# Copying the correlation from PSUM to SBUF before top-k selection, with updated semaphore counts in the attention phase and a new layout for the quantised hidden tile in the feed-forward phase

A Trainium2 kernel in raw Bass, reviewed for correctness before it was run.

## The reference

~~~python
import numpy as np
import jax
import jax.numpy as jnp
def _softmax(x, axis=-1):
    return jax.nn.softmax(x, axis=axis)
def _gelu(x):
    return jax.nn.gelu(x, approximate=True)
def _silu(x):
    return jax.nn.silu(x)
def _sigmoid(x):
    return jax.nn.sigmoid(x)
def _layernorm(x, axis=-1, eps=1e-05):
    m = jnp.mean(x, axis=axis, keepdims=True)
    v = jnp.var(x, axis=axis, keepdims=True)
    return (x - m) / jnp.sqrt(v + eps)
def _scatter_add(tgt, idx, src, axis=0):
    return tgt.at[idx].add(src)
def _segment_sum(src, seg, n):
    return jax.ops.segment_sum(src, seg, n)
kernel_name = 'mk_flamingo_gated_d1_seqx_r4_ea8c8d'
def setup_inputs(seed: int=0):
    np.random.seed(seed)
    _w = jnp.asarray
    def _rec_inputs():
        import jax
        import jax.numpy as jnp
        _rk = jax.random.key(seed)
        x = -0.000125 + 0.9999 * jax.random.normal(jax.random.fold_in(_rk, 1), (8, 256, 1024), jnp.float32)
        _lenS = 256 - jax.random.randint(jax.random.fold_in(_rk, 7), (8,), 0, max(1, 256 // 4) + 1, jnp.int32)
        _lenS2 = 256 - jax.random.randint(jax.random.fold_in(_rk, 8), (8,), 0, max(1, 256 // 4) + 1, jnp.int32)
        _ctx_4096P = jax.random.normal(jax.random.fold_in(_rk, 11), (8, 16, 1024), jnp.float32)
        _ctx_4096c = jax.random.dirichlet(jax.random.fold_in(_rk, 511), 0.3 * jnp.ones((16,), jnp.float32), (8, 256))
        _ctx_4096t = jnp.einsum('bsk,bkd->bsd', _ctx_4096c, _ctx_4096P)
        _ctx_4096t = _ctx_4096t * jax.lax.rsqrt(jnp.mean(jnp.square(_ctx_4096t)) + 1e-12) * 0.953939
        ctx_4096 = -1.52775e-05 + 0.999936 * (_ctx_4096t + 0.3 * jax.random.normal(jax.random.fold_in(_rk, 611), (8, 256, 1024), jnp.float32))
        _g = jax.random.normal(jax.random.fold_in(_rk, 9001), (2, 1), jnp.float32)
        _g = jnp.sign(_g) * jnp.maximum(jnp.abs(_g), 1.0) + (_g == 0) * 1.0
        g_xattn = _g[0]
        g_ffn = _g[1]
        return (x, ctx_4096, g_xattn, g_ffn)
    x, ctx_4096, g_xattn, g_ffn = _rec_inputs()
    def _L0_xattn_setup():
        import jax, jax.numpy as jnp
        import numpy as np
        H = 8
        C = 2
        def _autocorrelation(Q, K, V):
            B, L, D = Q.shape
            d = D // H
            q = Q.reshape(B, L, H, d).transpose(0, 2, 1, 3)
            k = K.reshape(B, L, H, d).transpose(0, 2, 1, 3)
            v = V.reshape(B, L, H, d).transpose(0, 2, 1, 3)
            qf = jnp.fft.fft(q, axis=2)
            kf = jnp.fft.fft(k, axis=2)
            corr = jnp.fft.ifft(qf * jnp.conj(kf), axis=2).real
            topk = int(C * np.log(L))
            w, idx = jax.lax.top_k(corr.transpose(0, 1, 3, 2), topk)
            w = jax.nn.softmax(w, axis=-1)
            pos = jnp.arange(L)[:, None]
            out = jnp.zeros_like(v)
            for i in range(topk):
                g = jnp.minimum(idx[:, :, None, :, i] + pos, L - 1)
                out = out + w[:, :, None, :, i] * jnp.take_along_axis(v, g, axis=2)
            return out.transpose(0, 2, 1, 3).reshape(B, L, D)
        key = jax.random.key(seed)
        k1, k2, k3 = jax.random.split(key, 3)
        B, L, D = (16, 128, 1024)
        Q = jax.random.normal(k1, (B, L, D), dtype=jnp.float32)
        K = jax.random.normal(k2, (B, L, D), dtype=jnp.float32)
        V = jax.random.normal(k3, (B, L, D), dtype=jnp.float32)
        return {'Q': Q, 'K': K, 'V': V}
    _L0_xattn_all = _L0_xattn_setup()
    _L0_xattn_in = {k: v for k, v in _L0_xattn_all.items() if k in ()}
    del _L0_xattn_all
    def _L0_ffn_setup():
        import jax, jax.numpy as jnp
        import numpy as np
        EPS = 1e-06
        QMAX = 127.0
        def _quant_act(x):
            s = jnp.max(jnp.abs(x), axis=-1, keepdims=True) / QMAX
            s = jnp.maximum(s, 1e-08)
            q = jnp.clip(jnp.round(x / s), -QMAX, QMAX)
            return (q, s)
        def _quant_w(W):
            ws = jnp.max(jnp.abs(W), axis=1, keepdims=True) / QMAX
            ws = jnp.maximum(ws, 1e-08)
            Wq = jnp.clip(jnp.round(W / ws), -QMAX, QMAX)
            return (Wq, ws)
        key = jax.random.key(seed)
        k1, k2, k3, k4, k5 = jax.random.split(key, 5)
        B, S, D, I = (4, 512, 1024, 2752)
        return {'hidden_states': jax.random.normal(k1, (B, S, D), dtype=jnp.float32), 'rmsnorm_weight': jax.random.uniform(k2, (D,), dtype=jnp.float32), 'Wg': jax.random.normal(k3, (I, D), dtype=jnp.float32) * 0.02, 'Wu': jax.random.normal(k4, (I, D), dtype=jnp.float32) * 0.02, 'Wd': jax.random.normal(k5, (D, I), dtype=jnp.float32) * 0.02}
    _L0_ffn_all = _L0_ffn_setup()
    _L0_ffn_in = {k: v for k, v in _L0_ffn_all.items() if k in ('rmsnorm_weight', 'Wg', 'Wu', 'Wd')}
    del _L0_ffn_all
    return {'x': x, 'ctx_4096': ctx_4096, 'g_xattn': g_xattn, 'g_ffn': g_ffn, 'L0_ffn_rmsnorm_weight': _L0_ffn_in['rmsnorm_weight'], 'L0_ffn_Wg': _L0_ffn_in['Wg'], 'L0_ffn_Wu': _L0_ffn_in['Wu'], 'L0_ffn_Wd': _L0_ffn_in['Wd']}
def reference(x, ctx_4096, g_xattn, g_ffn, L0_ffn_rmsnorm_weight, L0_ffn_Wg, L0_ffn_Wu, L0_ffn_Wd):
    import jax
    import jax.numpy as jnp
    def _L0_xattn_ref(Q, K, V):
        import jax, jax.numpy as jnp
        import numpy as np
        H = 8
        C = 2
        def _autocorrelation(Q, K, V):
            B, L, D = Q.shape
            d = D // H
            q = Q.reshape(B, L, H, d).transpose(0, 2, 1, 3)
            k = K.reshape(B, L, H, d).transpose(0, 2, 1, 3)
            v = V.reshape(B, L, H, d).transpose(0, 2, 1, 3)
            qf = jnp.fft.fft(q, axis=2)
            kf = jnp.fft.fft(k, axis=2)
            corr = jnp.fft.ifft(qf * jnp.conj(kf), axis=2).real
            topk = int(C * np.log(L))
            w, idx = jax.lax.top_k(corr.transpose(0, 1, 3, 2), topk)
            w = jax.nn.softmax(w, axis=-1)
            pos = jnp.arange(L)[:, None]
            out = jnp.zeros_like(v)
            for i in range(topk):
                g = jnp.minimum(idx[:, :, None, :, i] + pos, L - 1)
                out = out + w[:, :, None, :, i] * jnp.take_along_axis(v, g, axis=2)
            return out.transpose(0, 2, 1, 3).reshape(B, L, D)
        return _autocorrelation(Q, K, V)
    def _L0_ffn_ref(hidden_states, rmsnorm_weight, Wg, Wu, Wd):
        import jax, jax.numpy as jnp
        import numpy as np
        EPS = 1e-06
        QMAX = 127.0
        def _quant_act(x):
            s = jnp.max(jnp.abs(x), axis=-1, keepdims=True) / QMAX
            s = jnp.maximum(s, 1e-08)
            q = jnp.clip(jnp.round(x / s), -QMAX, QMAX)
            return (q, s)
        def _quant_w(W):
            ws = jnp.max(jnp.abs(W), axis=1, keepdims=True) / QMAX
            ws = jnp.maximum(ws, 1e-08)
            Wq = jnp.clip(jnp.round(W / ws), -QMAX, QMAX)
            return (Wq, ws)
        B, S, D = hidden_states.shape
        x = hidden_states.reshape(B * S, D)
        x = x * jax.lax.rsqrt(jnp.mean(x * x, axis=-1, keepdims=True) + EPS)
        x = x * rmsnorm_weight
        q, s = _quant_act(x)
        Wgq, wsg = _quant_w(Wg)
        Wuq, wsu = _quant_w(Wu)
        gate = jnp.einsum('td,id->ti', q, Wgq) * s * wsg.T
        up = jnp.einsum('td,id->ti', q, Wuq) * s * wsu.T
        h = jax.nn.silu(gate) * up
        q2, s2 = _quant_act(h)
        Wdq, wsd = _quant_w(Wd)
        out = jnp.einsum('ti,di->td', q2, Wdq) * s2 * wsd.T
        return out.reshape(B, S, D)
    x = x + jnp.tanh(g_xattn[0]) * _L0_xattn_ref(_layernorm(x, axis=-1), ctx_4096, ctx_4096)
    x = x + jnp.tanh(g_ffn[0]) * _L0_ffn_ref(_layernorm(x, axis=-1), L0_ffn_rmsnorm_weight, L0_ffn_Wg, L0_ffn_Wu, L0_ffn_Wd)
    return x
_drawn_inputs = setup_inputs
def setup_inputs(seed=0):
    import zlib
    import numpy as np
    out = dict(_drawn_inputs(seed))
    spreads = {}
    factors = {}
    for name, (base, spread) in spreads.items():
        noise = np.random.default_rng([zlib.crc32(name.encode()), seed]).standard_normal(out[name].shape)
        drawn = base * np.exp(spread * noise) if base else spread * noise
        out[name] = jnp.asarray(drawn.astype(out[name].dtype))
    for name, factor in factors.items():
        out[name] = (out[name] * factor).astype(out[name].dtype)
    return out
~~~

## The kernel before

This version failed with a data race:

~~~text
PsumBankConflict: PSUM bank conflict (core 0): DVE READ(corr) and the earlier PE WRITE(corr) both use PSUM bank 4, partitions 0-31, and nothing orders them: the earlier instruction is PE instruction #18 and engine DVE is only synchronized with PE instructions through #14. Two engines may not access one 2048-byte PSUM bank within the same 32-partition quadrant at the same time, reads included and whether or not their bytes overlap (here partitions 0-127 on PE and 0-127 on DVE): the bank is one single-ported RAM per partition and the hardware does not arbitrate. On trn2 the NEFF runs to completion and NRT reports TRAINIUM_NC_ERROR_TYPE_PSUM_COLLISION (NRT_EXEC_COMPLETED_WITH_ERR, code 1004), a colliding read can return corrupted data and a colliding Activation or DVE write is mostly dropped; measured for every pairing of a PE write, an Activation read or write and a DVE read or write in one block, clean across quadrants and across banks. Order the two with a semaphore wait, or put them on different banks. (neuron-cc's scheduler fences such pairs, in a pass concourse does not run; Tile serializes the accesses to each PSUM bank.)
Prior Instruction I-1271 :  PE Matmult out=[dt.float32@corr_set+256:[[1024, 128], [1, 256]]] in=[dt.float32@const_set+1792:[[2816, 128], [1, 256]], dt.float32@PT_set+1664:[[2048, 128], [1, 128]]] start_tensor_calc=False stop_tensor_calc=True tile_size=(128, 128) tile_position=(0, 0)  update:S[corr_done]++1
[cut]
~~~

Parts that the change does not touch are left out, as marked.

~~~python
import math
from contextlib import ExitStack
import concourse.bass as bass
from concourse import mybir
from concourse.alu_op_type import AluOpType as ALU
F32 = mybir.dt.float32
BF16 = mybir.dt.bfloat16
ACT = mybir.ActivationFunctionType
AX_X = mybir.AxisListType.X
P = 128
HALF = 512
HEADS = HALF // P
MAGIC = 1.5 * 2.0 ** 23
QMAX = 127.0
TAKEN = -3.0e38
LN_EPS = 1e-5
RMS_EPS = 1e-6
STEP_USES = 22
RING = 4
C_FWD = 0
C_FWDU = 4 * P
C_INV = 8 * P
C_AGG = C_INV + 4 * 256
C_SUM = C_AGG + 4 * P
C_IDENT = C_SUM + P
C_END = C_IDENT + P
def dft_constants():
    import numpy as np
    L = 2 * P
# ... lines 30 to 70 left out
def attention_and_weights(nc, sems, io, scratch):
    B, L, D = io["x"].shape
    I = io["wg"].shape[0]
    UNITS = 2 * B
    TOPK = int(2 * math.log(L))
    PER, ROWS = row_tiles(I, B)
    NK = D // P
    NI = -(-I // P)
    WD_HALF = NI // 2
    WD_GROUPS = [(0, 4), (4, 8), (8, 11)]
    assert L == 2 * P and D == 2 * HALF and len(ROWS) == 3 and NI == 22 and 8 < TOPK < 16
    ctx = ExitStack()
    with ctx:
        def sb(name, shape, dt=F32):
            return ctx.enter_context(nc.sbuf_tensor(name, shape, dt))
        def sem(name):
            return sems.enter_context(nc.semaphore(name))
# ... lines 88 to 93 left out
        mv = sb("mv", [P, 2, 2])
        veps = sb("veps", [P, 2])
        minus_half = sb("minus_half", [P, 2])
        rstd = sb("rstd", [P, 2])
        nmr = sb("nmr", [P, 2])
        qn = sb("qn", [P, 2, HALF])
        qf = sb("qf", [P, 2, HALF])
        kf = sb("kf", [P, 2, HALF])
        QS = sb("QS", [P, 2, HALF])
        KS = [sb(f"KS{h}", [P, 2, 2, HALF]) for h in range(2)]
        US = [sb(f"US{h}", [P, 2, 2, HALF]) for h in range(2)]
        PT = sb("PT", [P, 2, 2, HALF])
        M1 = sb("M1", [P, HEADS, 8])
        M2 = sb("M2", [P, HEADS, 8])
        nmax = sb("nmax", [P, HEADS])
        Z = sb("Z", [P, HEADS])
        rz = sb("rz", [P, HEADS])
        R = sb("R", [P, HEADS, L])
        W = sb("W", [P, HEADS, L])
        dg = sb("dg", [P, HEADS, P])
        WT = sb("WT", [P, 2, HALF])
        WS = sb("WS", [P, 2, 2, HALF])
        S0 = sb("S0", [P, 2, 2, HALF])
        S1 = sb("S1", [P, 2, 2, HALF])
        T0 = sb("T0", [P, 2, 2, HALF])
# ... lines 119 to 130 left out
        bank = [ctx.enter_context(nc.psum_tensor(f"bank{i}", [P, 512], F32)) for i in range(RING)]
        corr = ctx.enter_context(nc.psum_tensor("corr", [P, HEADS, L], F32))
        agg = [ctx.enter_context(nc.psum_tensor(f"agg{i}", [P, HALF], F32)) for i in range(2)]
# ... lines 134 to 148 left out
        bn_done = sem("bn_done")
        mv_done = sem("mv_done")
        veps_done = sem("veps_done")
        rstd_done = sem("rstd_done")
        ln_done = sem("ln_done")
        qn_done = sem("qn_done")
        fold_done = sem("fold_done")
        u_done = sem("u_done")
        ring_full = sem("ring_full")
        ring_free = sem("ring_free")
        prod_done = sem("prod_done")
        corr_done = sem("corr_done")
        top8_done = sem("top8_done")
        nmax_done = sem("nmax_done")
        rep8_done = sem("rep8_done")
        top16_done = sem("top16_done")
        pad_done = sem("pad_done")
        rep16_done = sem("rep16_done")
        exp_done = sem("exp_done")
        mask_done = sem("mask_done")
        rz_done = sem("rz_done")
        dg_done = sem("dg_done")
        aggp_done = sem("aggp_done")
        add_done = sem("add_done")
        agg_done = sem("agg_done")
# ... lines 174 to 182 left out
        def fwd(j):
            return const[:, C_FWD + j * P:C_FWD + (j + 1) * P]
        def fwdu(j):
            return const[:, C_FWDU + j * P:C_FWDU + (j + 1) * P]
        def inv(j):
            return const[:, C_INV + j * L:C_INV + (j + 1) * L]
        def agg_inv(j):
            return const[:, C_AGG + j * P:C_AGG + (j + 1) * P]
        class Step:
            def __init__(self, s, h, batch, front=True, back=True):
# ... lines 193 to 198 left out
                self.static = isinstance(s, int)
            def use(self, kind, i):
                n = self.at[kind] + i
                return self.first_use + n, bank[(self.first_bank + n) % RING]
# ... lines 203 to 222 left out
        def _(sp):
# ... lines 224 to 235 left out
            for q in steps(sp):
# ... lines 237 to 271 left out
                if q.front:
                    sp.wait_ge(ring_free, q.use("tw", 5)[0] + 1)
                    sp.sem_inc(held, 1)
                    sp.dma_start(wT_gu_d[h][batch], stage[:, :, :]).then_inc(stage_out, 16)
# ... lines 276 to 283 left out
        def _(pool):
            def row_rstd(batch):
                pool.wait_ge(veps_done, batch + 1)
                pool.tensor_tensor(rstd[:, :], veps[:, :], minus_half[:, :], ALU.pow).then_inc(rstd_done, 1)
            def fold(s, h, batch):
                pool.wait_ge(ctx_in[h], 16 * (batch + 1))
                pool.wait_ge(u_done, s)
                pool.tensor_tensor(kf[:, 0, :], ck[h][:, 0, :], ck[h][:, 1, :], ALU.add).then_inc(fold_done, 1)
                pool.tensor_tensor(kf[:, 1, :], ck[h][:, 0, :], ck[h][:, 1, :], ALU.subtract).then_inc(fold_done, 1)
                pool.wait_ge(qn_done, 2 * (s + 1))
                pool.tensor_tensor(qf[:, 0, :], qn[:, 0, :], qn[:, 1, :], ALU.add).then_inc(fold_done, 1)
                pool.tensor_tensor(qf[:, 1, :], qn[:, 0, :], qn[:, 1, :], ALU.subtract).then_inc(fold_done, 1)
            pool.memset(minus_half[:, :], -0.5).then_inc(set_up, 1)
            pool.memset(magic[:, :], MAGIC).then_inc(set_up, 1)
            pool.memset(am[:, :], 0.0).then_inc(set_up, 1)
            pool.memset(wdq[:, I:NI * P], 0.0).then_inc(set_up, 1)
            pool.wait_ge(set_up, 4)
            row_rstd(0)
            fold(0, 0, 0)
            for q in steps(pool):
                s, h, batch = q.s, q.h, q.batch
                if h == 1 and q.more_fronts():
                    row_rstd(batch + 1)
                if q.back:
                    for k in range(2):
                        pool.wait_ge(aggp_done, 6 * (s - 1) + 2 * k + 2)
                        pool.tensor_tensor(S0[:, k], S0[:, k], S1[:, k], ALU.add).then_inc(add_done, 1)
                if q.front and q.more_fronts():
                    fold(s + 1, 1 - h, batch if h == 0 else batch + 1)
        @block.scalar
        def _(act):
            def normalise(s, h, batch):
                act.wait_ge(ln_done, batch + 1)
                act.wait_ge(fold_done, 4 * s)
                for t in range(2):
                    act.activation(qn[:, t, :], xl[:, t, h * HALF:(h + 1) * HALF], ACT.Identity,
                                   bias=nmr[:, t:t + 1], scale=rstd[:, t:t + 1]).then_inc(qn_done, 1)
            def empty(q, kind, i, out, src=None):
                n, b = q.use(kind, i)
                act.wait_ge(ring_full, n + 1)
                act.activation(out, b[:, :] if src is None else src(b), ACT.Copy).then_inc(ring_free, 1)
            def empty_weights(q, g):
                if g == 0:
# ... lines 327 to 336 left out
            act.wait_ge(const_in, 16)
            act.activation(identb[:, :], ident, ACT.Copy).then_inc(ident_done, 1)
            act.wait_ge(gx_in, 16)
            act.activation(gt[:, :], gx[:, :], ACT.Tanh).then_inc(gate_done, 1)
            act.wait_ge(set_up, 4)
            normalise(0, 0, 0)
            for q in steps(act):
                s, h, batch = q.s, q.h, q.batch
                if q.front:
# ... lines 346 to 348 left out
                    if q.back:
                        act.wait_ge(aggp_done, 6 * (s - 1))
                    for i in range(4):
                        empty(q, "fwd", 2 + i, KS[h][:, i // 2, i % 2, :])
                    for i in range(4):
                        empty(q, "fwd", 6 + i, US[h][:, i // 2, i % 2, :])
                if q.back:
                    for i in range(2):
                        empty(q, "wt", i, WT[:, i, :])
                    act.wait_ge(aggp_done, 6 * (s - 1))
                    for i in range(4):
                        empty(q, "wfwd", i, WS[:, i // 2, i % 2, :])
                if q.front:
                    act.wait_ge(rw_done, s + 1)
                    for k, (o, n) in enumerate(ROWS):
                        act.activation(wrow[k][0:n, :], wrow[k][0:n, :], ACT.Identity,
                                       bias=magic[0:n, :], scale=rw[0:n, k:k + 1]).then_inc(y_done, 1)
                    if h == 0:
                        act.activation(wd[:, :], wd[:, :], ACT.Identity,
                                       bias=magic[:, :], scale=rw[:, 3:4]).then_inc(yd_done, 1)
                    if q.more_fronts():
                        normalise(s + 1, 1 - h, batch if h == 0 else batch + 1)
                    empty_weights(q, 0)
                    act.wait_ge(nmax_done, s + 1)
                    for n in range(HEADS):
                        act.activation(W[:, n, :], corr[:, n, :], ACT.Exp,
                                       bias=nmax[:, n:n + 1]).then_inc(exp_done, 1)
                    for g in range(1, 6):
                        empty_weights(q, g)
        @block.vector
        def _(dve):
            def row_stats(batch):
                dve.wait_ge(x_in, 16 * (batch + 1))
                for t in range(2):
                    for c in range(2):
                        dve.bn_stats(bn[:, t, c, :], xl[:, t, c * HALF:(c + 1) * HALF]).then_inc(bn_done, 1)
                dve.wait_ge(bn_done, 4 * (batch + 1))
                dve.sem_inc(held, 1)
                for t in range(2):
                    dve.bn_aggr(mv[:, t, :], bn[:, t, :, :]).then_inc(mv_done, 1)
                dve.wait_ge(mv_done, 2 * (batch + 1))
                dve.tensor_scalar(veps[:, :], mv[:, :, 1], LN_EPS, None, ALU.add).then_inc(veps_done, 1)
                dve.wait_ge(rstd_done, batch + 1)
                dve.scalar_tensor_tensor(out=nmr[:, :], in0=mv[:, :, 0], scalar=-1.0, in1=rstd[:, :],
                                         op0=ALU.mult, op1=ALU.mult).then_inc(ln_done, 1)
            row_stats(0)
            dve.wait_ge(set_up, 4)
            dve.wait_ge(const_in, 16)
            for q in steps(dve):
                s, h, batch = q.s, q.h, q.batch
                if q.front:
                    if q.back:
                        dve.wait_ge(corr_done, HEADS * s)
                    for k in range(2):
                        dve.wait_ge(ring_free, q.use("fwd", 3 + 2 * k)[0] + 1)
                        dve.tensor_tensor(PT[:, k], QS[:, :, :], KS[h][:, k], ALU.mult).then_inc(prod_done, 1)
                    seen = 7 * batch + (4 if h == 1 else 0)
                    for k, (o, n) in enumerate(ROWS):
                        dve.wait_ge(w_in[k], 16 * (s + 1))
                        dve.tensor_reduce(am[0:n, k:k + 1], wrow[k][0:n, :], AX_X, ALU.max,
                                          apply_absolute_value=True).then_inc(am_done, 1)
                    n = 3
                    if h == 0:
                        n = 4
                        dve.wait_ge(wd_in, 16 * (batch + 1))
                        dve.tensor_reduce(am[:, 3:4], wd[:, :], AX_X, ALU.max,
                                          apply_absolute_value=True).then_inc(am_done, 1)
                    dve.wait_ge(ws_out[h], (64 - 16 * h) * batch)
                    dve.wait_ge(am_done, seen + n)
                    dve.tensor_scalar(ws[h][:, 0:n], am[:, 0:n], 1.0 / QMAX, 1e-8, ALU.mult, ALU.max).then_inc(ws_done, 1)
                    dve.wait_ge(ws_done, s + 1)
                    dve.reciprocal(rw[:, 0:n], ws[h][:, 0:n]).then_inc(rw_done, 1)
                    if h == 1 and q.more_fronts():
                        row_stats(batch + 1)
                if q.back:
                    hb = 1 - h
                    dve.wait_ge(agg_done, 2 * (s - 1))
                    for out, spec, half in ((S0, KS, 0), (S1, US, 1), (T0, US, 0)):
                        if half == 0:
                            dve.wait_ge(ring_free, q.use("wfwd", 1)[0] + 1)
                        else:
                            dve.wait_ge(ring_free, q.use("wfwd", 3)[0] + 1)
                        for k in range(2):
                            dve.tensor_tensor(out[:, k], spec[hb][:, k], WS[:, half], ALU.mult).then_inc(aggp_done, 1)
                if q.front:
                    dve.wait_ge(y_done, 3 * (s + 1))
                    for k, (o, n) in enumerate(ROWS):
                        dve.tensor_scalar(wq[k][0:n, :], wrow[k][0:n, :], MAGIC, None, ALU.subtract).then_inc(wq_done, 1)
                    if h == 0:
                        dve.wait_ge(yd_done, batch + 1)
                        dve.tensor_scalar(wdq[:, 0:I], wd[:, :], MAGIC, None, ALU.subtract).then_inc(wdq_done, 1)
                    for n in range(HEADS):
                        dve.wait_ge(corr_done, HEADS * s + n + 1)
                        dve.sem_inc(held, 1)
                        dve.max(M1[:, n, :], corr[:, n, :]).then_inc(top8_done, 1)
                    dve.wait_ge(top8_done, HEADS * (s + 1))
                    dve.tensor_scalar(nmax[:, :], M1[:, :, 0], -1.0, None, ALU.mult).then_inc(nmax_done, 1)
                    for n in range(HEADS):
                        dve.match_replace(R[:, n, :], M1[:, n, :], corr[:, n, :], TAKEN).then_inc(rep8_done, 1)
                    for n in range(HEADS):
                        dve.wait_ge(rep8_done, HEADS * s + n + 1)
                        dve.sem_inc(held, 1)
                        dve.max(M2[:, n, :], R[:, n, :]).then_inc(top16_done, 1)
                    dve.wait_ge(top16_done, HEADS * (s + 1))
                    dve.memset(M2[:, :, TOPK - 8:8], TAKEN).then_inc(pad_done, 1)
                    dve.wait_ge(pad_done, s + 1)
                    dve.sem_inc(held, 1)
                    for n in range(HEADS):
                        dve.match_replace(R[:, n, :], M2[:, n, :], R[:, n, :], TAKEN).then_inc(rep16_done, 1)
                    for n in range(HEADS):
                        dve.wait_ge(rep16_done, HEADS * s + n + 1)
                        dve.wait_ge(exp_done, HEADS * s + n + 1)
                        dve.scalar_tensor_tensor(out=W[:, n, :], in0=R[:, n, :], scalar=-1.0e38, in1=W[:, n, :],
                                                 op0=ALU.is_lt, op1=ALU.mult,
                                                 accum_out=Z[:, n:n + 1]).then_inc(mask_done, 1)
                    dve.wait_ge(mask_done, HEADS * (s + 1))
                    dve.reciprocal(rz[:, :], Z[:, :]).then_inc(rz_done, 1)
                    dve.wait_ge(rz_done, s + 1)
                    for n in range(HEADS):
                        dve.tensor_scalar(dg[:, n, :], ident, rz[:, n:n + 1], None, ALU.mult).then_inc(dg_done, 1)
                if q.back:
                    dve.wait_ge(gate_done, 1)
# ... lines 471 to 476 left out
        def _(pe):
# ... lines 478 to 482 left out
            def transpose_weights(q, g):
# ... lines 484 to 492 left out
                else:
                    a, e = WD_GROUPS[g - 3]
                    for k in range(a, e):
                        c = h * WD_HALF + k
                        mm = pe.transpose(b[:, k - a, :], wdq[:, c * P:(c + 1) * P], identb[:, :])
                mm.then_inc(ring_full, 1)
            pe.wait_ge(set_up, 4)
            pe.wait_ge(ident_done, 1)
            for q in steps(pe):
                s, h, batch = q.s, q.h, q.batch
                if q.front:
# ... lines 504 to 509 left out
                    for i in range(4):
                        pe.matmul(ring(q, "fwd", 6 + i)[:, :], fwdu(i), ck[h][:, 1, :],
                                  start=True, stop=True).then_inc(ring_full, 1)
                    pe.wait_ge(ring_full, q.use("fwd", 9)[0] + 1)
                    pe.nop().then_inc(u_done, 1)
                if q.back:
                    pe.wait_ge(dg_done, HEADS * s)
                    for half in range(2):
                        b = ring(q, "wt", half)
                        for n in range(HEADS):
                            mm = pe.matmul(b[:, n * P:(n + 1) * P], W[:, n, half * P:(half + 1) * P], dg[:, n, :],
                                           start=True, stop=True)
                        mm.then_inc(ring_full, 1)
                    for i in range(4):
                        if i % 2 == 0:
                            pe.wait_ge(ring_free, q.use("wt", i // 2)[0] + 1)
                        pe.matmul(ring(q, "wfwd", i)[:, :], fwd(i % 2), WT[:, i // 2, :],
                                  start=True, stop=True).then_inc(ring_full, 1)
                if q.front:
                    pe.wait_ge(prod_done, 2 * (s + 1))
                    pe.wait_ge(rep8_done, HEADS * s)
                    pe.wait_ge(exp_done, HEADS * s)
                    for n in range(HEADS):
                        for j in range(4):
                            mm = pe.matmul(corr[:, n, :], PT[:, j // 2, j % 2, n * P:(n + 1) * P], inv(j),
                                           start=(j == 0), stop=(j == 3))
                        mm.then_inc(corr_done, 1)
                    transpose_weights(q, 0)
                if q.back:
                    pe.wait_ge(add_done, 2 * s)
                    pe.wait_ge(x1_done, 2 * (s - 1))
                    for j in range(4):
                        mm = pe.matmul(agg[0][:, :], agg_inv(j), S0[:, j // 2, j % 2, :], start=(j == 0), stop=(j == 3))
                    mm.then_inc(agg_done, 1)
                if q.front:
                    transpose_weights(q, 1)
                if q.back:
                    pe.wait_ge(aggp_done, 6 * s)
                    for j in range(4):
                        pe.matmul(agg[1][:, :], agg_inv(j), T0[:, j // 2, j % 2, :], start=(j == 0), stop=False)
# ... lines 550 to 554 left out
def feed_forward(nc, sems, io, scratch, out):
    B, L, D = io["x"].shape
    I = io["wg"].shape[0]
    NK = D // P
    NI = -(-I // P)
    LAST = I - (NI - 1) * P
    PER, _ = row_tiles(I, B)
    ctx = ExitStack()
    with ctx:
        def sb(name, shape, dt=F32):
            return ctx.enter_context(nc.sbuf_tensor(name, shape, dt))
        def sem(name):
            return sems.enter_context(nc.semaphore("f_" + name))
# ... lines 568 to 611 left out
        bank = [ctx.enter_context(nc.psum_tensor(f"gu{i}", [P, 2, L], F32)) for i in range(RING)]
        down = [ctx.enter_context(nc.psum_tensor(f"down{i}", [P, HALF], F32)) for i in range(3)]
        misc = ctx.enter_context(nc.psum_tensor("misc", [P, 512], F32))
        DOWN_BANK = (0, 1, 2, 1)
# ... lines 616 to 633 left out
        si_done = sem("si_done")
        hid_done = sem("hid_done")
        abs_done = sem("abs_done")
        mx_done = sem("mx_done")
        scaled_done = sem("scaled_done")
        magic_done = sem("magic_done")
        q2_done = sem("q2_done")
        s2raw_done = sem("s2raw_done")
        s2_done = sem("s2_done")
        rs2_done = sem("rs2_done")
        rr_done = sem("rr_done")
        s2g_done = sem("s2g_done")
        dgr_done = sem("dgr_done")
        down_full = sem("down_full")
        down_scaled = sem("down_scaled")
        y_done = sem("y_done")
        x1_d = scratch["x1"].rearrange("b (t p) d -> b t p d", p=P)
        out_d = out.rearrange("b (t p) d -> b t p d", p=P)
        def rows(i):
            return P if i < NI - 1 else LAST
        def q2(par, i):
            return hid[par][:, i, :].bitcast(BF16)[:, 0:L]
        class Step:
            def __init__(self, b, par, hidden=True, down=True, more=True):
                self.b, self.par, self.hidden, self.down, self.more = b, par, hidden, down, more
                self.first_bank = 2 * par
            def use(self, i):
                return NI * self.b + i, bank[(self.first_bank + i) % RING]
        def steps(eng):
            yield Step(0, 0, down=False)
            with eng.Fori(0, (B - 2) // 2) as k:
                yield Step(2 * k + 1, 1)
                yield Step(2 * k + 2, 0)
            yield Step(B - 1, 1, more=False)
            yield Step(B, 0, hidden=False, more=False)
        def misc_use(b, n):
            if n < 3:
                return n if isinstance(b, int) and b == 0 else 5 * b - 2 + n
            return 5 * b + n if isinstance(b, int) and b == B - 1 else 5 * b + n + 3
        PREP_AT = {3: 0, 11: 1}
        block = ctx.enter_context(nc.Block())
        @block.sync
        def _(sp):
            def load_x(b, t):
                if not (isinstance(b, int) and b == 0 and t == 0):
                    sp.wait_ge(prep["q"], 2 * b + t)
                    sp.sem_inc(held, 1)
# ... lines 681 to 712 left out
        @block.gpsimd
        def _(pool):
            pool.memset(minus_half, -0.5).then_inc(set_up, 1)
            pool.memset(magic, MAGIC).then_inc(set_up, 1)
            pool.memset(ones[:, :], 1.0).then_inc(set_up, 1)
            pool.wait_ge(set_up, 3)
            def roots(n):
                pool.wait_ge(prep["veps"], n + 1)
                pool.tensor_tensor(rstd, veps, minus_half, ALU.pow).then_inc(prep["rstd"], 1)
                pool.wait_ge(prep["ms2"], n + 1)
                pool.tensor_tensor(r2, ms2, minus_half, ALU.pow).then_inc(prep["r2"], 1)
            roots(0)
            roots(1)
# ... lines 726 to 730 left out
        def _(act):
# ... lines 732 to 734 left out
            def empty_misc(b, n, out, src):
                act.wait_ge(misc_full, misc_use(b, n) + 1)
                act.activation(out, src, ACT.Copy).then_inc(misc_free, 1)
            def empty_input(b, par):
                for t in range(2):
# ... lines 740 to 742 left out
            def magnitude(q, i):
                n = rows(i)
                use, bk = q.use(i)
                act.wait_ge(hid_done, use + 1)
                act.activation(bk[0:n, 0, :], hid[q.par][0:n, i, :], ACT.Abs).then_inc(abs_done, 1)
            act.wait_ge(const_in, 48)
            act.activation(identb[:, :], identf[:, :], ACT.Copy).then_inc(ident_done, 1)
            act.activation(gt, gf, ACT.Tanh).then_inc(gate_done, 1)
            act.wait_ge(set_up, 3)
# ... lines 752 to 778 left out
        def _(dve):
# ... lines 780 to 782 left out
            def prepare(n, t, par):
# ... lines 784 to 788 left out
                link(dve.bn_aggr(mv, bn), prep["mv"], n + 1)
                dve.tensor_scalar(veps, mv[:, 1:2], LN_EPS, None, ALU.add).then_inc(prep["veps"], 1)
                link(dve.scalar_tensor_tensor(out=xin[:, :], in0=xin[:, :], scalar=mv[:, 0:1], in1=wn[:, :],
                                              op0=ALU.subtract, op1=ALU.mult), prep["u"], n + 1)
                dve.tensor_reduce(amx, xin[:, :], AX_X, ALU.max, apply_absolute_value=True).then_inc(prep["amx"], 1)
                dve.wait_ge(prep["rstd"], n + 1)
                link(dve.scalar_tensor_tensor(out=ms, in0=mv[:, 1:2], scalar=rstd, in1=rstd,
                                              op0=ALU.mult, op1=ALU.mult), prep["ms"], n + 1)
                dve.tensor_scalar(ms2, ms, RMS_EPS, None, ALU.add).then_inc(prep["ms2"], 1)
                dve.wait_ge(prep["r2"], n + 1)
                link(dve.tensor_tensor(a_, rstd, r2, ALU.mult), prep["a"], n + 1)
# ... lines 800 to 804 left out
                dve.tensor_tensor(sc, a_, rs, ALU.mult).then_inc(prep["sc"], 1)
                dve.tensor_scalar(dg[:, t, :], identf[:, :], s, None, ALU.mult).then_inc(dgs_done, 1)
            def round_input(n, t):
                dve.wait_ge(prep["y"], n + 1)
                dve.tensor_scalar(qrow[:, t, :], xin[:, :], MAGIC, None, ALU.subtract).then_inc(prep["q"], 1)
            def hidden(q, i):
                b, par, n = q.b, q.par, rows(i)
                use, bk = q.use(i)
                dve.wait_ge(si_done, use + 1)
                t = hid[par][0:n, i, :]
                dve.scalar_tensor_tensor(out=t, in0=bk[0:n, 1, :], scalar=wsu[0:n, i:i + 1], in1=gs[i % 2][0:n, :],
                                         op0=ALU.mult, op1=ALU.mult).then_inc(hid_done, 1)
            def running_max(q, i):
                n = rows(i)
                use, bk = q.use(i)
                dve.wait_ge(abs_done, use + 1)
                if i == 0:
                    dve.tensor_copy(mx[:, :], bk[:, 0, :]).then_inc(mx_done, 1)
                else:
                    dve.wait_ge(mx_done, use)
                    dve.tensor_tensor(mx[0:n, :], bk[0:n, 0, :], mx[0:n, :], ALU.max).then_inc(mx_done, 1)
            def scale_hidden(b, par, i):
                n = rows(i)
                t = hid[par][0:n, i, :]
                dve.tensor_tensor(t, t, rb[0:n, :], ALU.mult).then_inc(scaled_done, 1)
            def take_magic_off(b, par, i):
                n = rows(i)
                dve.wait_ge(magic_done, NI * b + i + 1)
                dve.tensor_scalar(q2(par, i)[0:n, :], hid[par][0:n, i, :], MAGIC, None, ALU.subtract).then_inc(q2_done, 1)
            dve.wait_ge(const_in, 48)
            dve.wait_ge(set_up, 3)
            for t in range(2):
                prepare(t, t, 0)
                round_input(t, t)
            dve.wait_ge(scale_in, 64)
            for q in steps(dve):
                b, par = q.b, q.par
                if q.down:
                    dve.wait_ge(misc_free, misc_use(b - 1, 4) + 1)
                if q.hidden:
                    dve.wait_ge(misc_free, misc_use(b, 2) + 1)
                for i in range(NI + 2):
                    if q.hidden and i < NI:
                        n = rows(i)
                        use, bk = q.use(i)
                        dve.wait_ge(gu_full, use + 1)
                        dve.tensor_tensor(gs[i % 2][0:n, :], bk[0:n, 0, :], sbc[par][0:n, :], ALU.mult).then_inc(gs_done, 1)
                    if q.down and i < NI:
                        scale_hidden(b - 1, 1 - par, i)
                    if q.hidden and 0 < i <= NI:
                        hidden(q, i - 1)
                    if q.hidden and i > 1:
                        running_max(q, i - 2)
                    if q.down and 0 < i <= NI:
                        take_magic_off(b - 1, 1 - par, i - 1)
                    if q.more and i in PREP_AT:
                        prepare(2 * (b + 1) + PREP_AT[i], PREP_AT[i], 1 - par)
                    if q.more and i - 3 in PREP_AT:
                        round_input(2 * (b + 1) + PREP_AT[i - 3], PREP_AT[i - 3])
                if q.hidden:
                    s = scol[par]
                    dve.wait_ge(misc_full, misc_use(b, 3) + 1)
                    link(dve.tensor_reduce(hm, misc[:, 0:L].rearrange("p (t k) -> p t k", t=2), AX_X, ALU.max),
                         misc_free, misc_use(b, 3) + 1)
                    link(dve.tensor_tensor(s2raw, hm, s, ALU.mult), s2raw_done, b + 1)
                    link(dve.tensor_scalar(s2, s2raw, 1.0 / QMAX, 1e-8, ALU.mult, ALU.max), s2_done, b + 1)
                    link(dve.reciprocal(rs2, s2), rs2_done, b + 1)
                    link(dve.tensor_tensor(rr, rs2, s, ALU.mult), rr_done, b + 1)
                    for t in range(2):
                        dve.tensor_scalar(dg[:, t, :], identf[:, :], rr[:, t:t + 1], None, ALU.mult).then_inc(dgr_done, 1)
                    dve.wait_ge(gate_done, 1)
                    link(dve.tensor_scalar(s2g[par], s2, gt, None, ALU.mult), s2g_done, b + 1)
                if q.down:
                    dve.wait_ge(wd_in, 32)
                    for quarter in range(4):
# ... lines 880 to 886 left out
                        if c == 0:
                            dve.wait_ge(res_in, 16 * (2 * (b - 1) + t + 1))
                        dve.tensor_tensor(res[:, cols], bk[:, :], res[:, cols], ALU.add).then_inc(y_done, 1)
        @block.tensor
        def _(pe):
            def misc_wait(b, n):
                u = misc_use(b, n)
                if not (isinstance(u, int) and u == 0):
                    pe.wait_ge(misc_free, u)
            def input_transposed(b):
                for t in range(2):
                    pe.wait_ge(prep["q"], 2 * b + t + 1)
                    misc_wait(b, t)
                    for k in range(NK):
                        mm = pe.transpose(misc[:, :].bitcast(BF16)[:, k * P:(k + 1) * P],
                                          qrow[:, t, k * P:(k + 1) * P], identb[:, :])
                    mm.then_inc(misc_full, 1)
                pe.wait_ge(dgs_done, 2 * (b + 1))
                misc_wait(b, 2)
                pe.matmul(misc[:, 0:L], ones[:, :], dg[:, :, :], start=True, stop=True).then_inc(misc_full, 1)
            def down_project(b, quarter, par):
                t, c = quarter // 2, quarter % 2
                pe.wait_ge(y_done, 4 * b if quarter < 3 else 4 * b + 2)
                bk = down[DOWN_BANK[quarter]]
                for i in range(NI):
                    if quarter == 0:
                        pe.wait_ge(q2_done, NI * b + i + 1)
                    n = rows(i)
                    mm = pe.matmul(bk[:, :], q2(par, i)[0:n, t * P:(t + 1) * P],
                                   wdT[0:n, i, c * HALF:(c + 1) * HALF], start=(i == 0), stop=(i == NI - 1))
                mm.then_inc(down_full, 1)
            pe.wait_ge(const_in, 48)
            pe.wait_ge(set_up, 3)
            pe.wait_ge(ident_done, 1)
            input_transposed(0)
            for q in steps(pe):
                b, par = q.b, q.par
                if q.hidden:
                    pe.wait_ge(misc_free, misc_use(b, 1) + 1)
                    for i in range(NI):
                        n = rows(i)
                        if isinstance(b, int) and b == 0:
                            pe.wait_ge(gu_in[(i * P + n - 1) // PER], 32)
                        use, bk = q.use(i)
                        if not (isinstance(b, int) and b == 0 and i < RING):
                            pe.wait_ge(mx_done, use + 1 - RING)
                        for j, wT in enumerate((wgT, wuT)):
                            for k in range(NK):
                                mm = pe.matmul(bk[0:n, j, :], wT[:, k, i * P:i * P + n], qT[:, k, :],
                                               start=(k == 0), stop=(k == NK - 1))
                        mm.then_inc(gu_full, 1)
                if q.more:
                    input_transposed(b + 1)
                if q.hidden:
                    pe.wait_ge(mx_done, NI * (b + 1))
                    misc_wait(b, 3)
                    for t in range(2):
                        mm = pe.transpose(misc[:, t * P:(t + 1) * P], mx[:, t * P:(t + 1) * P], identf[:, :])
                    mm.then_inc(misc_full, 1)
                if q.down:
                    pe.wait_ge(wd_in, 32)
# ... lines 948 to 955 left out
def program(nc, io, out):
    B, L, D = io["x"].shape
    I = io["wg"].shape[0]
    def internal(name, shape, dt=F32):
        return nc.dram_tensor(name, shape, dt, kind="Internal").ap()
# ... lines 961 to 969 left out
INPUTS = {"x": "x", "ctx": "ctx_4096", "g_x": "g_xattn", "g_f": "g_ffn", "w_rms": "L0_ffn_rmsnorm_weight",
          "wg": "L0_ffn_Wg", "wu": "L0_ffn_Wu", "wd": "L0_ffn_Wd"}
def kernel(**inputs):
# ... lines 973 to 978 left out
    io = {k[3:]: nc.dram_tensor(k, a.shape, mybir.dt.from_np(a.dtype), kind="ExternalInput").ap()
          for k, a in arrays.items()}
    out = nc.dram_tensor("out", inputs["x"].shape, F32, kind="ExternalOutput").ap()
# ... lines 982 to 985 left out
~~~

## The change

The kernel computes FFT-style autocorrelation attention and an int8-style gated feed-forward layer with hand-placed semaphores. In this version ScalarE copies each finished PSUM bank of `corr`, two heads at a time, into a new SBUF tile `CR`. The top-k and exponential work then reads only SBUF, and TensorE may refill `corr` as soon as the copies are done. The GpSimd wait for the `S0 + S1` sums is re-indexed, a wait protects the two alternating `gs` tiles, and the bf16 hidden values are stored separately inside each 128-token half of their fp32 tile.

~~~diff
--- before.py
+++ after.py
@@ -102,8 +102,9 @@
         QS = sb("QS", [P, 2, HALF])
         KS = [sb(f"KS{h}", [P, 2, 2, HALF]) for h in range(2)]
         US = [sb(f"US{h}", [P, 2, 2, HALF]) for h in range(2)]
         PT = sb("PT", [P, 2, 2, HALF])
+        CR = sb("CR", [P, HEADS, L])
         M1 = sb("M1", [P, HEADS, 8])
         M2 = sb("M2", [P, HEADS, 8])
         nmax = sb("nmax", [P, HEADS])
         Z = sb("Z", [P, HEADS])
@@ -157,8 +158,9 @@
         ring_full = sem("ring_full")
         ring_free = sem("ring_free")
         prod_done = sem("prod_done")
         corr_done = sem("corr_done")
+        cr_done = sem("cr_done")
         top8_done = sem("top8_done")
         nmax_done = sem("nmax_done")
         rep8_done = sem("rep8_done")
         top16_done = sem("top16_done")
@@ -305,9 +307,9 @@
                 if h == 1 and q.more_fronts():
                     row_rstd(batch + 1)
                 if q.back:
                     for k in range(2):
-                        pool.wait_ge(aggp_done, 6 * (s - 1) + 2 * k + 2)
+                        pool.wait_ge(aggp_done, 6 * (s - 1) + k + 3)
                         pool.tensor_tensor(S0[:, k], S0[:, k], S1[:, k], ALU.add).then_inc(add_done, 1)
                 if q.front and q.more_fronts():
                     fold(s + 1, 1 - h, batch if h == 0 else batch + 1)
         @block.scalar
@@ -367,12 +369,16 @@
                         act.activation(wd[:, :], wd[:, :], ACT.Identity,
                                        bias=magic[:, :], scale=rw[:, 3:4]).then_inc(yd_done, 1)
                     if q.more_fronts():
                         normalise(s + 1, 1 - h, batch if h == 0 else batch + 1)
+                    act.wait_ge(rep8_done, HEADS * s)
+                    for n in range(2):
+                        act.wait_ge(corr_done, 2 * s + n + 1)
+                        act.activation(CR[:, 2 * n:2 * n + 2, :], corr[:, 2 * n:2 * n + 2, :], ACT.Copy).then_inc(cr_done, 1)
                     empty_weights(q, 0)
                     act.wait_ge(nmax_done, s + 1)
                     for n in range(HEADS):
-                        act.activation(W[:, n, :], corr[:, n, :], ACT.Exp,
+                        act.activation(W[:, n, :], CR[:, n, :], ACT.Exp,
                                        bias=nmax[:, n:n + 1]).then_inc(exp_done, 1)
                     for g in range(1, 6):
                         empty_weights(q, g)
         @block.vector
@@ -397,9 +403,9 @@
             for q in steps(dve):
                 s, h, batch = q.s, q.h, q.batch
                 if q.front:
                     if q.back:
-                        dve.wait_ge(corr_done, HEADS * s)
+                        dve.wait_ge(corr_done, 2 * s)
                     for k in range(2):
                         dve.wait_ge(ring_free, q.use("fwd", 3 + 2 * k)[0] + 1)
                         dve.tensor_tensor(PT[:, k], QS[:, :, :], KS[h][:, k], ALU.mult).then_inc(prod_done, 1)
                     seen = 7 * batch + (4 if h == 1 else 0)
@@ -437,18 +443,19 @@
                     if h == 0:
                         dve.wait_ge(yd_done, batch + 1)
                         dve.tensor_scalar(wdq[:, 0:I], wd[:, :], MAGIC, None, ALU.subtract).then_inc(wdq_done, 1)
                     for n in range(HEADS):
-                        dve.wait_ge(corr_done, HEADS * s + n + 1)
-                        dve.sem_inc(held, 1)
-                        dve.max(M1[:, n, :], corr[:, n, :]).then_inc(top8_done, 1)
+                        if n % 2 == 0:
+                            dve.wait_ge(cr_done, 2 * s + n // 2 + 1)
+                            dve.sem_inc(held, 1)
+                        dve.max(M1[:, n, :], CR[:, n, :]).then_inc(top8_done, 1)
                     dve.wait_ge(top8_done, HEADS * (s + 1))
                     dve.tensor_scalar(nmax[:, :], M1[:, :, 0], -1.0, None, ALU.mult).then_inc(nmax_done, 1)
                     for n in range(HEADS):
-                        dve.match_replace(R[:, n, :], M1[:, n, :], corr[:, n, :], TAKEN).then_inc(rep8_done, 1)
+                        dve.match_replace(R[:, n, :], M1[:, n, :], CR[:, n, :], TAKEN).then_inc(rep8_done, 1)
+                    dve.wait_ge(rep8_done, HEADS * (s + 1))
+                    dve.sem_inc(held, 1)
                     for n in range(HEADS):
-                        dve.wait_ge(rep8_done, HEADS * s + n + 1)
-                        dve.sem_inc(held, 1)
                         dve.max(M2[:, n, :], R[:, n, :]).then_inc(top16_done, 1)
                     dve.wait_ge(top16_done, HEADS * (s + 1))
                     dve.memset(M2[:, :, TOPK - 8:8], TAKEN).then_inc(pad_done, 1)
                     dve.wait_ge(pad_done, s + 1)
@@ -526,15 +533,15 @@
                         pe.matmul(ring(q, "wfwd", i)[:, :], fwd(i % 2), WT[:, i // 2, :],
                                   start=True, stop=True).then_inc(ring_full, 1)
                 if q.front:
                     pe.wait_ge(prod_done, 2 * (s + 1))
-                    pe.wait_ge(rep8_done, HEADS * s)
-                    pe.wait_ge(exp_done, HEADS * s)
+                    pe.wait_ge(cr_done, 2 * s)
                     for n in range(HEADS):
                         for j in range(4):
                             mm = pe.matmul(corr[:, n, :], PT[:, j // 2, j % 2, n * P:(n + 1) * P], inv(j),
                                            start=(j == 0), stop=(j == 3))
-                        mm.then_inc(corr_done, 1)
+                        if n % 2 == 1:
+                            mm.then_inc(corr_done, 1)
                     transpose_weights(q, 0)
                 if q.back:
                     pe.wait_ge(add_done, 2 * s)
                     pe.wait_ge(x1_done, 2 * (s - 1))
@@ -651,9 +658,9 @@
         out_d = out.rearrange("b (t p) d -> b t p d", p=P)
         def rows(i):
             return P if i < NI - 1 else LAST
         def q2(par, i):
-            return hid[par][:, i, :].bitcast(BF16)[:, 0:L]
+            return hid[par][:, i, :].bitcast(BF16).rearrange("p (t k) -> p t k", t=2)[:, :, 0:P]
         class Step:
             def __init__(self, b, par, hidden=True, down=True, more=True):
                 self.b, self.par, self.hidden, self.down, self.more = b, par, hidden, down, more
                 self.first_bank = 2 * par
@@ -829,9 +836,9 @@
                 dve.tensor_tensor(t, t, rb[0:n, :], ALU.mult).then_inc(scaled_done, 1)
             def take_magic_off(b, par, i):
                 n = rows(i)
                 dve.wait_ge(magic_done, NI * b + i + 1)
-                dve.tensor_scalar(q2(par, i)[0:n, :], hid[par][0:n, i, :], MAGIC, None, ALU.subtract).then_inc(q2_done, 1)
+                dve.tensor_scalar(q2(par, i)[0:n, :, :], hid[par][0:n, i, :].rearrange("p (t k) -> p t k", t=2), MAGIC, None, ALU.subtract).then_inc(q2_done, 1)
             dve.wait_ge(const_in, 48)
             dve.wait_ge(set_up, 3)
             for t in range(2):
                 prepare(t, t, 0)
@@ -846,8 +853,10 @@
                 for i in range(NI + 2):
                     if q.hidden and i < NI:
                         n = rows(i)
                         use, bk = q.use(i)
+                        if not (isinstance(b, int) and b == 0 and i < 2):
+                            dve.wait_ge(hid_done, use - 1)
                         dve.wait_ge(gu_full, use + 1)
                         dve.tensor_tensor(gs[i % 2][0:n, :], bk[0:n, 0, :], sbc[par][0:n, :], ALU.mult).then_inc(gs_done, 1)
                     if q.down and i < NI:
                         scale_hidden(b - 1, 1 - par, i)
@@ -911,9 +920,9 @@
                 for i in range(NI):
                     if quarter == 0:
                         pe.wait_ge(q2_done, NI * b + i + 1)
                     n = rows(i)
-                    mm = pe.matmul(bk[:, :], q2(par, i)[0:n, t * P:(t + 1) * P],
+                    mm = pe.matmul(bk[:, :], q2(par, i)[0:n, t, :],
                                    wdT[0:n, i, c * HALF:(c + 1) * HALF], start=(i == 0), stop=(i == NI - 1))
                 mm.then_inc(down_full, 1)
             pe.wait_ge(const_in, 48)
             pe.wait_ge(set_up, 3)
~~~

## The check

The check is the build for the chip, then a run in the instruction-level simulator with its race detector on. The run must end, and the outputs must be finite and agree with the reference within bounds. The ways it can end:

A. it passes
B. a data race: two accesses to the same memory (SBUF, PSUM or DRAM) that nothing orders, a PSUM bank conflict among them
C. a semaphore race: a wait that different increments can meet, or an increment or clear that is not ordered with a wait and can change what the wait sees
D. deadlock or hang: instructions wait on each other for ever, whether the build finds the cycle, the simulator stops, or the run times out
E. NaN or inf turns up in an output or on the way
F. wrong values: finite, but they differ from the reference by more than the check allows
G. a read of memory that was never written or still holds another tile's data, or an access out of bounds
H. the build refuses the kernel: no space, an operand or instruction that the hardware rules do not allow, or a check of the builder such as low-precision accumulation
I. the chip stops the program with an error

## The review, before the run

**`corr` in PSUM.** Four ring banks, `corr` (4 × 256 fp32, two banks) and two `agg` banks fill all eight. Each bank of `corr` holds two heads.
- The old conflict was DVE reading head 0 while PE wrote head 1 in the same bank.
- PE now increments `corr_done` only at `n % 2 == 1`, so the count reaches 2s+1 and 2s+2 in step s. ACT waits for `2 * s + n + 1` before reading `corr[:, 2 * n:2 * n + 2, :]`, which is exactly the finished bank.
- The next write is behind `pe.wait_ge(cr_done, 2 * s)`. DVE no longer touches `corr`.
- The `PT` reuse wait was rescaled to `corr_done, 2 * s`, which matches two increments per step.

**`CR` in SBUF.**
- DVE `max` waits for `cr_done` 2s+1 before heads 0 and 1, and 2s+2 before heads 2 and 3.
- ACT overwrites it after `rep8_done >= HEADS * s`, the last DVE read of the previous step.
- ACT's own Exp reads it after `nmax_done`, which follows every `max` and so every copy. Exp of step s-1 precedes the next overwrite through `exp_done`, DVE and `rw_done`.

**Deadlock.** ACT now blocks on `corr_done` before `empty_weights(q, 0)`.
- PE's correlation needs `prod_done`, and the `wt` banks emptied. ACT empties `fwd`, `wt` and `wfwd` earlier in the same step.
- DVE issues `PT` before anything that needs ACT's later work.
- GpSimd's fold for step s+1 needs `normalise(s + 1)`, which still precedes the copy. No cycle found.

**`S0 + S1`.** `aggp_done` advances S0k0, S0k1, S1k0, S1k1, T0k0, T0k1. The sum for k needs counts 3 and 4, and `6 * (s - 1) + k + 3` gives them. The old value for k=0 was 2, too early. `add_done` 2s and `agg_done` 2(s-1) agree with one back half per step from s=1.

**Top-k.** TOPK is int(2 ln 256) = 11, so eight plus three entries are taken. The `M2` padding matches entries already marked `TAKEN`. The single `rep8_done` wait for all heads is stronger than the four it replaces.

**`gs` reuse.** `use` is 22b+i, and after `hidden(i-2)` `hid_done` is `use - 1`. At i=0 of a later batch the value is 22b-1, the previous tile 20, which used `gs[0]`. At i=1 it is 22b, tile 21. The awaited instruction is always earlier in DVE's program, so the wait cannot block for ever.

**`q2` layout.**
- An fp32 row of 256 becomes 512 bf16 slots viewed as [2, 256], with the first 128 of each half used. PE reads `q2(par, i)[0:n, t, :]`, the same tokens as before.
- The Trainium skill's page "VectorE: DVE Perf Modes" says that a two-port mode splits the access along its outermost dimension and warns about overlapping operands. Here each port writes only inside the half it reads, at bytes 2k against reads at 4k.

**Feed-forward counts.** `misc_use` gives 0–2 for batch 0's input, 3–5 for batch 1's input, and 6 and 7 for batch 0's maxima. It continues without gaps to batch 7. `misc_free` is incremented by both ACT and DVE, but each use is serialised through PE.

**Space.** `CR` adds 4 KiB per partition. The visible tiles and likely sizes for the hidden ones total about 180 KiB, under the 208 KiB usable.

**Numerics.** The copy is fp32 to fp32. A flip at the eleventh place carries negligible softmax weight.

**Least trusted.** The earlier run stopped in the first step, so the back half, the loop trips and the feed-forward phase had not been reached by the detector. The omitted lines (SP loads, the residual update, the end of `agg[1]`, and the ACT loop in `feed_forward`) could hold another unordered pair. In the visible code every suspicion closes.

Chances: A 64%, B 16%, C 3%, D 5%, E 1%, F 6%, G 1%, H 3%, I 1%.

Forecast: A

## The result

The version passed the check.

## Why

The race message shows what had to change. The earlier PE write has `corr_set+256` as output and updates `corr_done`, so it is the last matmul of head 1. DVE was synchronised only through an instruction four earlier, one head's worth of `j` matmuls. Heads 0 and 1 share a 2 KiB bank, so DVE's read for one head met PE's write for the other.

**`corr`.** Three lines now carry the order.
- PE counts only under `if n % 2 == 1:`, so a count means that a whole bank is finished.
- ACT waits for `2 * s + n + 1` before it copies that bank.
- PE refills behind `pe.wait_ge(cr_done, 2 * s)`, which covers both copies of every earlier step.

Had the increment stayed on every head, ACT's first wait in step 0 would pass at count 1, after head 0 alone. The same conflict would return with ACT as the reader. Head 1's first matmul, for which `start=(j == 0)` is true, does not harm head 0. The Trainium skill's page "PSUM — Partial Sum Buffer" says that a first matmul clears the bank's written bits and not its data, and head 0's sum is complete by then.

**Rescaled wait.** In DVE's code the wait on `corr_done` stands before the `PT` products. In PE's code the wait on `prod_done` stands before the correlation. With `HEADS * s` left in place, DVE in step 1 would wait for 4 while step 0 gives 2. PE's step 1 would wait for `prod_done` 4, which DVE would never supply: a hang. `2 * s` avoids it.

**`CR`.** DVE reads it behind `cr_done`. ACT overwrites it behind `act.wait_ge(rep8_done, HEADS * s)`, which covers the last DVE reader of the previous step. ACT's own Exp reads are covered by a longer path: the DVE mask waits for `exp_done`, and `rw_done` of the next step follows it.

**`S0 + S1`.** DVE counts S0k0, S0k1, S1k0, S1k1. GpSimd now waits for 3 and 4. The old value for k = 0 was 2, at which S1k0 need not exist.

**`gs`.** The tile with the same parity finishes at `hid_done` = `use - 1`, across batches too: for i = 0 that is 22b − 1, after tile 20. The awaited `hidden` call is earlier in DVE's own order, so the wait cannot block for ever.

**`q2`.** Writer and reader changed together: `[:, :, 0:P]`, then `[0:n, t, :]`. A reader left on the old flat `[:, 0:L]` slice would for t = 1 have taken bf16 slots 128 to 255, which hold leftover fp32 bytes and no rounded result.

**What is not settled.** The earlier run decides only that the bank conflict was real. No run leaves out the `S0`, `gs`, `q2` or top-k wait edits one at a time, so whether each was needed for this check is not run. The pass covers the omitted lines as a whole, without showing what orders them.

## On a chip

The Trainium skill's page "VectorE: DVE Perf Modes" says that in a two-port mode the second port writes its half while the first is still reading, so the old flat in-place `q2` slice could go wrong on a chip. By the code, the new layout keeps each port's writes inside the half it reads, but whether the simulator models this is not shown. Nothing shown reports a chip run of this version, so timing and activation-table accuracy there are open.

## The review in hindsight

The forecast was right. The deciding step was to follow each semaphore through its new unit: `corr_done` and `cr_done` go up by two per step, and the waits in PE, ACT and DVE were each checked against that count. It then tested the new ACT wait for a cycle and found `normalise(s + 1)`, the `wt` and `wfwd` emptying and the `PT` products all ahead of it.

Two statements were given without their working. "The earlier run stopped in the first step" is supported: step 0's printed code alone has 4 `fwdu` and 16 correlation matmuls on PE, so an 18th PE instruction falls within it if the numbering starts at the beginning. "A flip at the eleventh place carries negligible softmax weight" was not computed. The pass shows agreement within bounds, not that such a flip would be harmless.

The space figure of about 180 KiB rested partly on guessed sizes. The build's acceptance settles that point, and the estimate does not. The 16% left for a data race reflected that much of the program had not been reached by the earlier run; one pass does not show whether that figure was well chosen.

## What to carry to other kernels

When two results share a PSUM bank, signal the reader once per finished bank and not once per result, because simultaneous accesses by two engines to one bank within the same 32-partition quadrant collide even when their bytes differ. When the number of increments per step changes, rescale every wait on that semaphore, including those that only guard the reuse of another buffer. When a consumer moves to an SBUF copy, check at least four orders: the copy after the last write, the readers after the copy, the refill after the copy, and the next copy after the last reader.
